# A change to a kernel

A Trainium2 kernel in Tile. Each change is traced through the code before it is run; then its result is given, and at the end why.

## The inputs

From the reference program:

~~~python
kernel_name = 'mk_cond_resid_d2_seqx_r8_4ef627'
~~~

The reference program's inputs, by name, type and shape:

~~~text
x: float32 [64, 32, 512]
itok_B_0_15: int32 [64]
itok_Bx16_0_63: int32 [64, 16]
itok_B_207_1644: int32 [64]
L0_cond_weights: float32 [16, 32, 32]
L1_cond_Wq: float32 [4096, 512]
L1_cond_Wk: float32 [1024, 512]
L1_cond_Wv: float32 [1024, 512]
L1_cond_Wo: float32 [512, 4096]
L1_cond_q_norm_w: float32 [128]
L1_cond_k_norm_w: float32 [128]
L1_cond_k_cache: float32 [64, 32, 8, 128]
L1_cond_v_cache: float32 [64, 32, 8, 128]
~~~

## The kernel

This version passes the check below. Parts that the changes do not touch are left out, as marked.

~~~python
import math
from contextlib import ExitStack
import numpy as np
import concourse.bass as bass
import concourse.tile as tile
from concourse import mybir
from concourse.masks import make_identity
from concourse._compat import with_exitstack
F32 = mybir.dt.float32
I32 = mybir.dt.int32
AF = mybir.ActivationFunctionType
ALU = mybir.AluOpType
AX = mybir.AxisListType
PSUM = bass.MemoryType.PSUM
DRAM = bass.MemoryType.DRAM
P = 128
B, S, HID = 64, 32, 512
D, HQ, HK = 128, 32, 8
REP = HQ // HK
PAGES, PSIZE, NPP = 64, 32, 16
L = NPP * PSIZE
LK = L + S
NCOND = 16
BT = P // S
NT = B // BT
NHH = 2
GH = HK // NHH
QH = GH * REP
KC = HID // P
VC = L // P
THETA = 10000.0
EPS = 1e-6
SCALE = 1.0 / math.sqrt(D)
NEG = -1e30
PSLOT = P // PSIZE
TWO_PI = 2.0 * math.pi
C1 = 6.28125
C2 = float((np.float32(TWO_PI - C1).view(np.uint32) & np.uint32(0xFFFFF000)).view(np.float32))
# ... lines 39 to 47 stand in the diff
    ctx: ExitStack,
    tc: tile.TileContext,
    x: bass.AP,
    cond: bass.AP,
    lens: bass.AP,
    lens_row: bass.AP,
    pages: bass.AP,
    pages_v: bass.AP,
    w_cond: bass.AP,
    wq: bass.AP,
    wk: bass.AP,
    wv: bass.AP,
    wo: bass.AP,
    qn_w: bass.AP,
    kn_w: bass.AP,
    kt: bass.AP,
    vc: bass.AP,
    inv_freq: bass.AP,
    out: bass.AP,
):
    nc = tc.nc
# ... lines 69 to 104 stand in the diff
    sin = const.tile([P, NT, HD], F32, tag="sin", name="sin")
# ... lines 106 to 122 stand in the diff
        nc.vector.scalar_tensor_tensor(red, turns, -C2, red, ALU.mult, ALU.add)
        nc.vector.scalar_tensor_tensor(red, turns, -C3, red, ALU.mult, ALU.add)
        nc.vector.tensor_scalar(red, red, PI_IN, -PI_IN, ALU.min, ALU.max)
        nc.scalar.activation(sin[:, t0:t1, :].rearrange("p t f -> p (t f)"), red, AF.Sin)
        nc.scalar.activation(turns, red, AF.Abs)
        nc.scalar.activation(
            cos[:, t0:t1, :].rearrange("p t f -> p (t f)"),
            turns,
            AF.Sin,
# ... lines 132 to 169 stand in the diff
    v_tab = [
        dram.tile([ZROW + 1, GH * (D + 1)], F32, tag=f"v_tab{hh}", name=f"v_tab{hh}")
        for hh in range(NHH)
    ]
    acc_d = [dram.tile([P, HID], F32, tag=f"acc_d{t}", name=f"acc_d{t}") for t in range(NT)]
    def run(exact):
        with ExitStack() as pools:
            steps_of(exact, pools)
    def steps_of(exact, pools):
        def pool(name, bufs, **kw):
            return pools.enter_context(
                tc.tile_pool(name=f"{name}_{int(exact)}", bufs=bufs, **kw)
            )
        wpool = pool("weights", 1)
        kv = pool("kv", 1 if exact else 2)
        act = pool("act", 2)
        work = pool("work", 2)
        small = pool("small", 4)
        if exact:
# ... lines 189 to 192 left out
        else:
            ps_s = pool("ps_s", 2, space=PSUM)
            ps_o = pool("ps_o", 2, space=PSUM)
            ps_p = pool("ps_p", BT, space=PSUM)
        uid = f"x{int(exact)}"
        v_bufs = [
            wpool.tile([P, VC, GH, D + 1], F32, tag=f"v{i}", name=f"v{i}_{uid}")
            for i in range(2)
        ]
        vn_bufs = [
            wpool.tile([P, GH, D + 1], F32, tag=f"vn{i}", name=f"vn{i}_{uid}")
# ... lines 204 to 210 stand in the diff
                src = wo[(hh * QH + g * REP) * D : (hh * QH + (g + 1) * REP) * D, :]
            else:
                src = (wk if kind == "k" else wv)[:, hh * GH * D : (hh + 1) * GH * D]
            t = wpool.tile(
                [P, 4, 512], F32, tag=f"w{kind}{g}", name=f"w{kind}{g}_{hh}_{uid}"
            )
            wt[kind, hh, g] = t
# ... lines 218 to 226 stand in the diff
                out=w_sel,
                out_offset=None,
                in_=w_cond,
                in_offset=bass.IndirectOffsetOnAxis(ap=cond_idx[:, t : t + 1], axis=0),
            )
            return w_sel
        def load_x(t):
            xt = work.tile([P, HID], F32, tag="acc", name=f"xt_{t}_{uid}", bufs=3)
            nc.sync.dma_start(xt, x[t * P : (t + 1) * P, :])
            return xt, load_cond_weights(t)
        last_k = []
# ... lines 238 to 244 stand in the diff
                    engines=[mybir.EngineType.SP],
                    min_val=0,
                    max_val=PAGES - 1,
                    skip_runtime_bounds_check_because="a block table names pages of the cache",
                )
            for j in range(NPP):
                ins = nc.sync.dma_start(
                    k_raw[:, j, :, :].rearrange("p g r -> p (g r)"),
                    kt[hh, bass.ds(page[j], 1)].rearrange("o d e -> (o d) e"),
                )
            last_k[:] = [ins.ins]
# ... lines 256 to 313 stand in the diff
                st.acc = work.tile([P, HID], F32, tag="acc", name=f"acc_{st.name}", bufs=3)
                nc.sync.dma_start(st.acc, acc_d[t])
                st.x1t = work.tile([P, KC, P], F32, tag="x1t", name=f"x1t_{st.name}", bufs=1)
# ... lines 317 to 332 stand in the diff
            pm = ps_p.tile([P, KC, P], F32, tag="pp", name=f"px1t_{st.name}")
            for c in range(KC):
                nc.tensor.transpose(pm[:, c, :], st.acc[:, c * P : (c + 1) * P], ident)
            st.x1t = work.tile([P, KC, P], F32, tag="x1t", name=f"x1t_{st.name}", bufs=1)
            nc.scalar.copy(st.x1t, pm)
            nc.sync.dma_start(x1t_d[st.t], st.x1t.rearrange("p c q -> p (c q)"))
        def rot_tables(st):
            st.rot = {}
            c, s = cos[:, st.t, :], sin[:, st.t, :]
            for name, w in norm_w.items():
                cw = work.tile(
                    [P, 2, HD],
                    F32,
                    tag=f"cw_{name}",
                    name=f"cw_{name}_{st.name}",
                    bufs=1,
                )
                sw = work.tile(
                    [P, 2, HD],
                    F32,
                    tag=f"sw_{name}",
                    name=f"sw_{name}_{st.name}",
                    bufs=1,
                )
                w1, w2 = w[:, 0:HD], w[:, HD:D]
                nc.gpsimd.tensor_tensor(cw[:, 0, :], w1, c, ALU.mult)
                nc.gpsimd.tensor_tensor(cw[:, 1, :], w2, c, ALU.mult)
                nc.vector.scalar_tensor_tensor(
                    sw[:, 0, :], w2, -1.0, s, ALU.mult, ALU.mult
                )
                nc.gpsimd.tensor_tensor(sw[:, 1, :], w1, s, ALU.mult)
                st.rot[name] = cw, sw
# ... lines 365 to 371 left out
        def norm_rope(st, pp, name, kind):
            cw, sw = st.rot[kind]
            p4 = pp.rearrange("p (h e f) -> p h e f", h=4, e=2)
            sq = work.tile([P, 4, D], F32, tag="w2", name=f"sq_{name}", bufs=1)
            nc.scalar.activation(
                sq.rearrange("p h d -> p (h d)"), pp, AF.Square, scale=1.0 / math.sqrt(D)
            )
            ms = small.tile([P, 4], F32, tag="ms", name=f"ms_{name}")
            nc.vector.tensor_reduce(ms, sq, AX.X, ALU.add)
            nc.vector.tensor_scalar_add(ms, ms, EPS)
            rs = small.tile([P, 4], F32, tag="rs", name=f"rs_{name}")
            nc.gpsimd.tensor_tensor(rs, ms, minus_half, ALU.pow)
            r = work.tile([P, 4, 2, HD], F32, tag="w1", name=f"rope_{name}")
            u = work.tile([P, 4, 2, HD], F32, tag="w2", name=f"ropeu_{name}", bufs=1)
            nc.vector.tensor_tensor(
                r.rearrange("p h e f -> p h (e f)"),
                pp.rearrange("p (h d) -> p h d", h=4),
                cw.rearrange("p e f -> p (e f)").unsqueeze(1).to_broadcast([P, 4, D]),
                ALU.mult,
            )
            for e in range(2):
                nc.vector.tensor_tensor(
                    u[:, :, e, :],
                    p4[:, :, 1 - e, :],
                    sw[:, e, :].unsqueeze(1).to_broadcast([P, 4, HD]),
                    ALU.mult,
                )
            nc.vector.tensor_tensor(r, r, u, ALU.add)
            rd = r.rearrange("p h e f -> p h (e f)")
            nc.vector.tensor_tensor(
                rd, rd, rs.unsqueeze(2).to_broadcast([P, 4, D]), ALU.mult
            )
            return rd
        def transposed(rd, name):
            pt = ps_p.tile([P, 4, P], F32, tag="pp", name=f"pt_{name}")
            for h in range(4):
# ... lines 408 to 414 stand in the diff
        def k_b(st):
            pt = transposed(st.k_rope, f"k_{st.name}")
            st.kn = act.tile([P, GH, P], F32, tag="kn", name=f"kn_{st.name}")
            nc.scalar.copy(st.kn, pt)
        def v_a(st):
            pp = project(st, wt["v", st.hh, 0], f"pp_v_{st.name}")
            st.vn = vn_bufs[st.n % 2]
            nc.scalar.copy(st.vn[:, :, 0:D], pp.rearrange("p (g d) -> p g d", g=GH))
        def q_a(st, g):
            name = f"q_{st.name}_{g}"
            pp = project(st, wt["q", st.hh, g], f"pp_{name}")
            st.qt[g] = norm_rope(st, pp, name, "q")
        def q_b(st, g):
            pt = transposed(st.qt[g], f"q_{st.name}_{g}")
            qt = act.tile([P, BT, REP, S], F32, tag=f"qt{g}", name=f"qt_{st.name}_{g}")
            nc.scalar.copy(
                qt.rearrange("p b h s -> p h b s"),
                pt.rearrange("p h (b s) -> p h b s", b=BT),
            )
            st.qt[g] = qt
        def out_proj(st):
            po = ps_p.tile([P, HID], F32, tag="pp", name=f"pout_{st.name}")
            for i in range(QH):
                nc.tensor.matmul(
                    po,
                    st.ot[:, i, :],
                    wt["o", st.hh, i // 4][:, i % 4, :],
                    start=(i == 0),
                    stop=(i == QH - 1),
                )
            nc.vector.tensor_tensor(st.acc, po, st.acc, ALU.add)
            if st.hh == 0:
# ... lines 447 to 461 stand in the diff
            def __init__(self, st, bt):
                self.st, self.bt = st, bt
                self.n = st.n * BT + bt
                self.name = f"{st.name}_{bt}"
                self.b = st.t * BT + bt
                self.k_raw = load_k(st.hh, self.b)
                self.k, self.pr = {}, {}
            def load_values(self):
                self.v_t = load_v(self.st.hh, self.b)
        def queries(ba, g):
            return ba.st.qt[g][:, ba.bt].rearrange("p h s -> p (h s)")
        def head_keys(ba, g):
            k = work.tile([P, NPP, PSIZE], F32, tag="kh", name=f"kh_{ba.name}_{g}", bufs=4)
            nc.vector.tensor_copy(k, ba.k_raw[:, :, g, :])
            ba.k[g] = k.rearrange("p j r -> p (j r)")
        def scores(ba, g):
            ps = ps_s.tile([P, VC, P], F32, tag="ps", name=f"ps_{ba.name}_{g}")
            for c in range(VC):
                nc.tensor.matmul(
                    ps[:, c, :],
                    ba.k[g][:, c * P : (c + 1) * P],
                    queries(ba, g),
                    start=True,
                    stop=True,
                )
            pr = work.tile([P, VC, P], F32, tag="pr", name=f"pr_{ba.name}_{g}", bufs=3)
            nc.scalar.activation(pr, ps, AF.Exp, scale=SCALE)
            ba.pr[g] = pr
        def new_scores(st):
            ps = ps_p.tile([P, GH, P], F32, tag="pp", name=f"psn_{st.name}")
            for g in range(GH):
                for bt in range(BT):
                    own = slice(bt * S, (bt + 1) * S)
                    nc.tensor.matmul(
                        ps[own, g, :],
                        st.kn[:, g, own],
                        st.qt[g][:, bt].rearrange("p h s -> p (h s)"),
                        start=True,
                        stop=True,
                    )
            st.pn = work.tile([P, GH, P], F32, tag="pn", name=f"pn_{st.name}", bufs=1)
            nc.scalar.activation(st.pn, ps, AF.Exp, scale=SCALE)
        def new_values(st, g0):
            if g0 == 0:
                st.nv = work.tile(
                    [P, BT, GH, D + 1], F32, tag="nv", name=f"nv_{st.name}", bufs=1
                )
            pv = [
                ps_p.tile([P, 2, D + 1], F32, tag="pp", name=f"pnv_{st.name}_{g0}_{bt}")
                for bt in range(BT)
            ]
            for i in range(2):
                for bt in range(BT):
                    own = slice(bt * S, (bt + 1) * S)
                    nc.tensor.matmul(
                        pv[bt][:, i, :],
                        st.pn[own, g0 + i, :],
                        st.vn[own, g0 + i, :],
                        start=True,
                        stop=True,
                    )
            for bt in range(BT):
                nc.scalar.copy(st.nv[:, bt, g0 : g0 + 2, :], pv[bt])
        def values(ba, g):
            if g % 2 == 0:
                ba.po = ps_o.tile([P, 2, D + 1], F32, tag="po", name=f"po_{ba.name}_{g}")
            for c in range(VC):
                nc.tensor.matmul(
                    ba.po[:, g % 2, :],
                    ba.pr[g][:, c, :],
                    ba.v_t[:, c, g, :],
                    start=(c == 0),
                    stop=(c == VC - 1),
                )
            if g == 0:
                ba.o = work.tile([P, GH, D], F32, tag="o", name=f"o_{ba.name}", bufs=1)
            if g % 2:
                both = slice(g - 1, g + 1)
                t = ba.st.nv[:, ba.bt, both, :]
                nc.vector.tensor_tensor(t, ba.po, t, ALU.add)
                rd = rden[:, ba.n, both]
                nc.vector.reciprocal(rd, t[:, :, D])
                nc.vector.tensor_tensor(
                    ba.o[:, both, :],
                    t[:, :, 0:D],
                    rd.unsqueeze(2).to_broadcast([P, 2, D]),
                    ALU.mult,
                )
        def turn(ba):
            nc.vector.transpose(
                ba.st.ot[:, :, ba.bt * S : (ba.bt + 1) * S],
                ba.o.rearrange("p g (j d) -> p (g j) d", d=S),
            )
        def exact_batch(ba, key_no):
            st, bt = ba.st, ba.bt
            ba.load_values()
            vn_b = kv.tile([S, GH, D + 1], F32, tag="vn_b", name=f"vn_b_{ba.name}")
            nc.gpsimd.dma_start(vn_b, st.vn[bt * S : (bt + 1) * S, :, :])
            mask = kv.tile([P, LK], F32, tag="mask", name=f"mask_{ba.name}")
            nc.vector.tensor_scalar(
                mask, key_no, lens_all[:, ba.b : ba.b + 1], NEG, ALU.is_ge, ALU.mult
            )
            for g in range(GH):
                name = f"{ba.name}_{g}"
# ... lines 566 to 570 left out
                nc.tensor.matmul(
                    ps[:, L:LK],
                    q,
                    st.kn[:, g, bt * S : (bt + 1) * S],
# ... lines 575 to 577 left out
                p = work.tile([P, LK], F32, tag="sm", name=f"sm_{name}")
                nm = small.tile([P, 1], F32, tag="nm", name=f"nm_{name}")
                nc.vector.tensor_tensor_reduce(
                    p, ps, mask, -SCALE, 3.0e38, ALU.add, ALU.min, nm
# ... lines 582 to 586 left out
                nc.vector.tensor_scalar(p, p, rd, None, ALU.mult)
                pt = ps_t.tile([P, VC, P], F32, tag="pt", name=f"ppt_{name}")
                for c in range(VC):
                    nc.tensor.transpose(pt[:, c, :], p[:, c * P : (c + 1) * P], ident)
                po = ps_o.tile([P, 2, P], F32, tag="po", name=f"po_{name}")
                nc.tensor.transpose(po[0:S, 1, :], p[:, L:LK], ident)
                pts = work.tile([P, VC + 1, P], F32, tag="pts", name=f"pts_{name}")
                nc.scalar.copy(pts[:, 0:VC, :], pt)
                nc.scalar.copy(pts[0:S, VC, :], po[0:S, 1, :])
                o = po[:, 0, :]
                for c in range(VC):
                    nc.tensor.matmul(
                        o, ba.v_t[:, c, g, 0:D], pts[:, c, :], start=(c == 0), stop=False
                    )
                nc.tensor.matmul(
                    o, vn_b[:, g, 0:D], pts[0:S, VC, :], start=False, stop=True
                )
                nc.vector.tensor_copy(
                    st.ot[:, g * REP : (g + 1) * REP, bt * S : (bt + 1) * S],
                    o.rearrange("p (h s) -> p h s", h=REP),
                )
        steps = [Step(n) for n in range(NHH * NT)]
        x_next = load_x(0)
        if exact:
            nc.gpsimd.memset(vn_bufs[0], 0.0)
            nc.gpsimd.memset(vn_bufs[1], 0.0)
            key_no = wpool.tile([P, LK], F32, tag="key_no", name="key_no")
            key_no_i = work.tile([P, LK], I32, tag="sm", name="key_no_i")
            nc.gpsimd.iota(key_no_i, pattern=[[1, LK]], base=0, channel_multiplier=0)
            nc.vector.tensor_copy(key_no, key_no_i)
            nc.vector.memset(key_no[:, L:LK], -1e9)
            for st in steps:
                if st.t == 0:
                    load_w("k", st.hh)
# ... lines 621 to 628 stand in the diff
                k_b(st)
                v_a(st)
                for g in range(GH):
                    q_a(st, g)
                    q_b(st, g)
                new_ot(st)
                for bt in range(BT):
# ... lines 636 to 695 stand in the diff
                    scores(this, g)
                    if slot == 0:
# ... lines 698 to 709 stand in the diff
                    if g == 1 and turned is not None:
                        turn(turned)
                    if later is not None:
# ... lines 713 to 720 stand in the diff
                if n < NHH * NT * BT:
                    later = Batch(steps[n // BT], n % BT)
        values(*valued)
        turn(turned)
        out_proj(steps[-1])
        rd = rden.rearrange("p n g -> p (n g)")
        good = work.tile([P, NHH * NT * BT * GH], F32, tag="w1", name="good")
        nc.vector.tensor_scalar(good, rd, DEN_LOW, None, ALU.is_ge)
        nc.vector.scalar_tensor_tensor(good, rd, DEN_HIGH, good, ALU.is_le, ALU.mult)
        count = small.tile([P, 1], F32, tag="ms", name="count")
        nc.vector.tensor_reduce(count, good, AX.X, ALU.add)
        ones = small.tile([P, 1], F32, tag="rs", name="ones")
        nc.vector.memset(ones, 1.0)
        pc = ps_p.tile([1, 1], F32, tag="pp", name="pcount")
        nc.tensor.matmul(pc, count, ones, start=True, stop=True)
        nc.vector.tensor_scalar(
            redo, pc, float(P * NHH * NT * BT * GH), None, ALU.not_equal
# ... lines 738 to 743 stand in the diff
def _laid_out(i):
    c = np.ascontiguousarray
    by_token = lambda a: c(np.repeat(a, S).reshape(NT, P).T)
    bt = i["itok_Bx16_0_63"]
    return {
        "x": c(i["x"]).reshape(B * S, HID),
        "cond": by_token(i["itok_B_0_15"]),
        "lens": by_token(i["itok_B_207_1644"]),
        "lens_row": c(i["itok_B_207_1644"]).reshape(1, B),
        "pages": c(bt),
        "pages_v": c(np.repeat(bt.reshape(B * VC, PSLOT), PSIZE, axis=1).T),
        "w_cond": c(i["L0_cond_weights"]).reshape(NCOND * S, S),
# ... lines 756 to 759 left out
        "qn_w": c(i["L1_cond_q_norm_w"]).reshape(1, D),
        "kn_w": c(i["L1_cond_k_norm_w"]).reshape(1, D),
        "kt": c(
            i["L1_cond_k_cache"]
            .reshape(PAGES, PSIZE, NHH, GH, D)
            .transpose(2, 0, 4, 3, 1)
        ).reshape(NHH, PAGES, D, GH * PSIZE),
        "vc": c(i["L1_cond_v_cache"]).reshape(PAGES * PSIZE * NHH, GH * D),
        "inv_freq": (THETA ** (-np.arange(0, D, 2) / D)).astype(np.float32).reshape(1, D // 2),
    }
def kernel(**inputs):
# ... lines 771 to 774 left out
    for name, a in _laid_out({k: np.asarray(v) for k, v in inputs.items()}).items():
        arrays[f"in_{name}_dram"] = a
        args.append(
            nc.dram_tensor(
                f"in_{name}_dram", a.shape, mybir.dt.from_np(a.dtype), kind="ExternalInput"
            ).ap()
        )
    args.append(nc.dram_tensor("out_0_dram", (B * S, HID), F32, kind="ExternalOutput").ap())
# ... lines 783 to 785 left out
    return r.results[0]["out_0_dram"].reshape(B, S, HID)
~~~

## The check

Each version is built for the chip and then run in the instruction-level simulator with its race detector on. The run must end, and the outputs must be finite and agree with the reference within bounds. A version can fail by a data race, a semaphore race, a deadlock, NaN or inf, wrong values, a read of memory that it has not written, or a refusal by the build. The simulator fills memory that was never written with NaN and refuses most reads of bytes that still belong to an earlier tile. Tile gives a tile its slot at its first write; tiles of one tag take their slots in the order in which the code first writes them, while other ready work may be reordered; a deadlock over slots is found when the kernel is built.

## Change 1, to the kernel above

~~~diff
--- before.py
+++ after.py
@@ -39,9 +39,10 @@
 C3 = TWO_PI - C1 - C2
 ROUND = 12582912.0
 PI_IN = 3.1415925
+ZROW = PAGES * PSIZE
+DIRECT = 2 * BT
 PIECES = PAGES * PSIZE // P
-ZROW = PAGES * PSIZE
-DIRECT = BT
+TRIG = 2
 DEN_LOW, DEN_HIGH = 1e-15, 1e15
 @with_exitstack
 def cond_resid_paged_attention_kernel(
@@ -69,36 +70,41 @@
     HD = D // 2
     const = ctx.enter_context(tc.tile_pool(name="const", bufs=1))
     dram = ctx.enter_context(tc.tile_pool(name="dram", bufs=1, space=DRAM))
+    whole = ExitStack()
+    whole.enter_context(
+        tc.manual_schedule(engines={mybir.EngineType.SP, mybir.EngineType.Pool})
+    )
+    opening = ExitStack()
+    opening.enter_context(tc.manual_schedule())
     cond_sb = const.tile([P, NT], I32, tag="cond", name="cond_sb")
     nc.sync.dma_start(cond_sb, cond)
+    lens_sb = const.tile([P, NT], I32, tag="lens", name="lens_sb")
+    nc.scalar.dma_start(lens_sb, lens)
+    freq = const.tile([P, HD], F32, tag="freq", name="freq")
+    nc.scalar.dma_start(freq, inv_freq.partition_broadcast(P))
+    norm_w = {}
+    for name, src in (("q", qn_w), ("k", kn_w)):
+        norm_w[name] = const.tile([P, D], F32, tag=f"norm_{name}", name=f"norm_{name}")
+        nc.scalar.dma_start(norm_w[name], src.partition_broadcast(P))
     pages_sb = const.tile([B, NPP], I32, tag="pages", name="pages_sb")
-    nc.sync.dma_start(pages_sb, pages)
-    pages_v_sb = const.tile([P, B * VC], I32, tag="pages_v", name="pages_v_sb")
-    nc.sync.dma_start(pages_v_sb, pages_v)
-    lens_sb = const.tile([P, NT], I32, tag="lens", name="lens_sb")
-    nc.sync.dma_start(lens_sb, lens)
+    nc.scalar.dma_start(pages_sb, pages)
     lens_all_i = const.tile([P, B], I32, tag="lens_all_i", name="lens_all_i")
-    nc.sync.dma_start(lens_all_i, lens_row.partition_broadcast(P))
+    nc.scalar.dma_start(lens_all_i, lens_row.partition_broadcast(P))
     part_i = const.tile([P, 1], I32, tag="part_i", name="part_i")
     nc.gpsimd.iota(part_i, pattern=[[0, 1]], base=0, channel_multiplier=1)
+    ident = const.tile([P, P], F32, tag="ident", name="ident")
+    make_identity(nc, ident)
     row_i = const.tile([P, 1], I32, tag="row_i", name="row_i")
     nc.vector.tensor_scalar(row_i, part_i, S - 1, None, ALU.bitwise_and)
     row = const.tile([P, 1], F32, tag="row", name="row")
     nc.vector.tensor_copy(row, row_i)
+    cond_idx = const.tile([P, NT], I32, tag="cond_idx", name="cond_idx")
+    nc.vector.tensor_scalar(cond_idx, cond_sb, float(S), row, ALU.mult, ALU.add)
     part = const.tile([P, 1], F32, tag="part", name="part")
     nc.vector.tensor_copy(part, part_i)
-    cond_idx = const.tile([P, NT], I32, tag="cond_idx", name="cond_idx")
-    nc.vector.tensor_scalar(cond_idx, cond_sb, float(S), row, ALU.mult, ALU.add)
-    ident = const.tile([P, P], F32, tag="ident", name="ident")
-    make_identity(nc, ident)
     v_idx = const.tile([P, B, VC], I32, tag="v_idx", name="v_idx")
-    valid = const.tile([P, B, VC], F32, tag="valid", name="valid")
-    v_row = const.tile([P, B * VC], I32, tag="v_row", name="v_row")
-    norm_w = {}
-    for name, src in (("q", qn_w), ("k", kn_w)):
-        w = const.tile([P, D], F32, tag=f"norm_{name}", name=f"norm_{name}")
-        norm_w[name] = w, src
-    freq = const.tile([P, HD], F32, tag="freq", name="freq")
+    valid = const.tile([P, DIRECT, VC], F32, tag="valid", name="valid")
+    v_row = const.tile([P, DIRECT * VC], I32, tag="v_row", name="v_row")
     pos = const.tile([P, NT], F32, tag="pos", name="pos")
     lens_all = const.tile([P, B], F32, tag="lens_all", name="lens_all")
     cos = const.tile([P, NT, HD], F32, tag="cos", name="cos")
@@ -106,17 +112,22 @@
     half_pi = const.tile([P, 1], F32, tag="half_pi", name="half_pi")
     minus_half = const.tile([P, GH], F32, tag="minus_half", name="minus_half")
     rden = const.tile([P, NHH * NT * BT, GH], F32, tag="rden", name="rden")
-    def angles(t0, t1, tmp):
-        n = (t1 - t0) * HD
-        ang, turns, red = (tmp[:, i, 0:n] for i in range(3))
-        for t in range(t0, t1):
-            nc.vector.tensor_scalar(
-                ang[:, (t - t0) * HD : (t - t0 + 1) * HD],
-                freq,
-                pos[:, t : t + 1],
-                None,
-                ALU.mult,
-            )
+    key_no = {}
+    def positions():
+        nc.vector.memset(half_pi, math.pi / 2)
+        nc.vector.memset(minus_half, -0.5)
+        nc.vector.tensor_copy(pos, lens_sb)
+        nc.vector.tensor_scalar(pos, pos, row, None, ALU.add)
+    def angles(t0, tmp):
+        t1 = t0 + TRIG
+        n = TRIG * HD
+        ang, turns, red = (tmp[:, i, :] for i in range(3))
+        nc.vector.tensor_tensor(
+            ang.rearrange("p (t f) -> p t f", f=HD),
+            freq.unsqueeze(1).to_broadcast([P, TRIG, HD]),
+            pos[:, t0:t1].unsqueeze(2).to_broadcast([P, TRIG, HD]),
+            ALU.mult,
+        )
         nc.vector.tensor_scalar(turns, ang, 1.0 / TWO_PI, ROUND, ALU.mult, ALU.add)
         nc.vector.tensor_scalar(turns, turns, ROUND, None, ALU.subtract)
         nc.vector.scalar_tensor_tensor(red, turns, -C1, ang, ALU.mult, ALU.add)
@@ -132,38 +143,34 @@
             bias=half_pi,
             scale=-1.0,
         )
-    def tables_a(tmp):
-        for name in norm_w:
-            w, src = norm_w[name]
-            nc.sync.dma_start(w, src.partition_broadcast(P))
-            norm_w[name] = w
-        nc.sync.dma_start(freq, inv_freq.partition_broadcast(P))
-        nc.vector.memset(half_pi, math.pi / 2)
-        nc.vector.memset(minus_half, -0.5)
-        nc.vector.tensor_copy(pos, lens_sb)
-        nc.vector.tensor_scalar(pos, pos, row, None, ALU.add)
-        angles(0, 1, tmp)
-    def gather_rows(at):
-        nc.vector.tensor_copy(lens_all, lens_all_i)
+    def keys_there(to, n):
         for c in range(VC):
-            key = const.tile([P, 1], F32, tag=f"key{c}", name=f"key{c}")
-            nc.vector.tensor_scalar_add(key, part, float(c * P))
-            nc.vector.tensor_scalar(valid[:, :, c], lens_all, key, None, ALU.is_gt)
+            nc.vector.tensor_scalar(to[:, :, c], lens_all[:, 0:n], key_no[c], None, ALU.is_gt)
+    def cached_rows(pages_at):
         row2 = const.tile([P, 1], F32, tag="row2", name="row2")
         nc.vector.tensor_scalar(row2, row, float(NHH), None, ALU.mult)
         nc.vector.tensor_scalar(
-            v_row, pages_v_sb, float(PSIZE * NHH), row2, ALU.mult, ALU.add
+            v_row,
+            pages_at[:, 0 : DIRECT * VC],
+            float(PSIZE * NHH),
+            row2,
+            ALU.mult,
+            ALU.add,
         )
+        nc.vector.tensor_copy(lens_all, lens_all_i)
+        for c in range(VC):
+            key_no[c] = const.tile([P, 1], F32, tag=f"key{c}", name=f"key{c}")
+            nc.vector.tensor_scalar_add(key_no[c], part, float(c * P))
+        keys_there(valid, DIRECT)
+    def table_rows(pages_at, there, at):
+        keys_there(there.rearrange("p (b c) -> p b c", c=VC), B)
         past = const.tile([P, 1], F32, tag="past", name="past")
         nc.vector.tensor_scalar_add(past, row, -float(ZROW))
-        nc.vector.tensor_scalar(at, pages_v_sb, float(PSIZE), past, ALU.mult, ALU.add)
-        nc.vector.tensor_tensor(at, at, valid.rearrange("p b c -> p (b c)"), ALU.mult)
+        nc.vector.tensor_scalar(at, pages_at, float(PSIZE), past, ALU.mult, ALU.add)
+        nc.vector.tensor_tensor(at, at, there, ALU.mult)
         nc.vector.tensor_scalar_add(
             v_idx.rearrange("p b c -> p (b c)"), at, float(ZROW)
         )
-    def tables_b(kv):
-        for t0, t1 in ((1, NT // 2), (NT // 2, NT)):
-            angles(t0, t1, kv.tile([P, 3, 8 * HD], F32, tag="k_t", name=f"trig{t0}"))
     x1t_d = [
         dram.tile([P, KC * P], F32, tag=f"x1t_d{t}", name=f"x1t_d{t}") for t in range(NT)
     ]
@@ -204,7 +211,7 @@
             for i in range(2)
         ]
         wt = {}
-        def load_w(kind, hh, g=0, eng=None):
+        def load_w(kind, hh, g=0):
             if kind == "q":
                 src = wq[:, (hh * QH + g * REP) * D : (hh * QH + (g + 1) * REP) * D]
             elif kind == "o":
@@ -218,9 +225,9 @@
             if kind == "o" and not exact:
                 src = src.rearrange("(h j p) e -> h p j e", h=REP, p=S)
                 for h in range(REP):
-                    (eng or nc.gpsimd).dma_start(t[h * S : (h + 1) * S, :, :], src[h])
+                    nc.sync.dma_start(t[h * S : (h + 1) * S, :, :], src[h])
                 return
-            (eng or nc.gpsimd).dma_start(t, src.rearrange("(c p) e -> p c e", p=P))
+            nc.sync.dma_start(t, src.rearrange("(c p) e -> p c e", p=P))
         def load_cond_weights(t):
             w_sel = work.tile([P, S], F32, tag="w_sel", name=f"w_sel_{t}_{uid}")
             nc.gpsimd.indirect_dma_start(
@@ -238,7 +245,7 @@
         def load_k(hh, b):
             k_raw = kv.tile([P, NPP, GH, PSIZE], F32, tag="k_t", name=f"k_t_{hh}_{b}_{uid}")
             with ExitStack() as order:
-                if last_k:
+                if exact and last_k:
                     order.enter_context(tc.issue_after(last_k[0]))
                 _, page = nc.values_load_multi_w_load_instructions(
                     pages_sb[b : b + 1, :],
@@ -256,58 +263,54 @@
             return k_raw
         def load_v(hh, b):
             v_t = v_bufs[b % 2]
-            if exact or hh or b >= DIRECT:
+            if not exact and not hh and b < DIRECT:
                 for c in range(VC):
+                    raw = work.tile([P, GH, D], F32, tag="raw", name=f"raw_{b}_{c}")
                     nc.gpsimd.indirect_dma_start(
-                        out=v_t[:, c, :, :].rearrange("p g d -> p (g d)"),
+                        out=raw.rearrange("p g d -> p (g d)"),
                         out_offset=None,
-                        in_=v_tab[hh],
+                        in_=vc,
                         in_offset=bass.IndirectOffsetOnAxis(
-                            ap=v_idx[:, b, c : c + 1], axis=0
+                            ap=v_row[:, b * VC + c : b * VC + c + 1], axis=0
                         ),
                     )
+                    ok = valid[:, b, c : c + 1]
+                    nc.vector.tensor_scalar(v_t[:, c, :, 0:D], raw, ok, None, ALU.mult)
+                    nc.vector.tensor_copy(v_t[:, c, :, D], ok.to_broadcast([P, GH]))
                 return v_t
-            raw = wpool.tile([P, VC, GH * D], F32, tag="wo3", name=f"raw_{b}")
             for c in range(VC):
                 nc.gpsimd.indirect_dma_start(
-                    out=raw[:, c, :],
+                    out=v_t[:, c, :, :].rearrange("p g d -> p (g d)"),
                     out_offset=None,
-                    in_=vc,
-                    in_offset=bass.IndirectOffsetOnAxis(
-                        ap=v_row[:, b * VC + c : b * VC + c + 1], axis=0
-                    ),
-                )
-                ok = valid[:, b, c : c + 1]
-                nc.vector.tensor_scalar(
-                    v_t[:, c, :, 0:D],
-                    raw[:, c, :].rearrange("p (g d) -> p g d", g=GH),
-                    ok,
-                    None,
-                    ALU.mult,
-                )
-                nc.vector.tensor_copy(v_t[:, c, :, D], ok.to_broadcast([P, GH]))
+                    in_=v_tab[hh],
+                    in_offset=bass.IndirectOffsetOnAxis(ap=v_idx[:, b, c : c + 1], axis=0),
+                )
             return v_t
+        staged = []
         def table_piece(hh, i):
-            st = work.tile([P, GH, D + 1], F32, tag="stage", name=f"tab{hh}_{i}", bufs=1)
-            nc.gpsimd.memset(st[:, :, D : D + 1], 1.0)
+            st = work.tile([P, GH, D + 1], F32, tag="raw", name=f"tab{hh}_{i}")
+            nc.vector.memset(st[:, :, D : D + 1], 1.0)
             nc.sync.dma_start(
                 st[:, :, 0:D],
                 vc.rearrange("(p k h) (g d) -> h k p g d", p=P, h=NHH, g=GH)[hh, i],
             )
+            staged.append((hh, i, st))
+        def store_piece():
+            hh, i, st = staged.pop()
             nc.sync.dma_start(
                 v_tab[hh][0:ZROW, :].rearrange("(p k) e -> k p e", p=P)[i],
                 st.rearrange("p g d -> p (g d)"),
             )
-            if i == 0:
-                zeros = work.tile([1, GH * (D + 1)], F32, tag="stage", name=f"zero{hh}", bufs=1)
-                nc.gpsimd.memset(zeros, 0.0)
-                nc.sync.dma_start(v_tab[hh][ZROW : ZROW + 1, :], zeros)
+        def zero_row(hh):
+            zeros = work.tile([1, GH * (D + 1)], F32, tag="raw", name=f"zeros{hh}")
+            nc.vector.memset(zeros, 0.0)
+            nc.sync.dma_start(v_tab[hh][ZROW : ZROW + 1, :], zeros)
         class Step:
             def __init__(self, n):
                 self.n, self.hh, self.t = n, n // NT, n % NT
                 self.name = f"{n}_{uid}"
                 self.qt = {}
-        def x1_a(st):
+        def x1_a(st, mix=True):
             nonlocal x_next
             t = st.t
             if st.hh:
@@ -317,16 +320,19 @@
                 nc.sync.dma_start(st.x1t.rearrange("p c q -> p (c q)"), x1t_d[t])
                 return
             st.acc, w_sel = x_next
-            bd = work.tile([P, P], F32, tag="bd", name=f"bd_{st.name}")
+            st.bd = bd = work.tile([P, P], F32, tag="bd", name=f"bd_{st.name}")
             nc.gpsimd.memset(bd, 0.0)
             for i in range(BT):
                 blk = slice(i * S, (i + 1) * S)
                 nc.vector.tensor_copy(bd[blk, blk], w_sel[blk, :])
+            if mix:
+                x1_c(st)
+            if t + 1 < NT and exact:
+                x_next = load_x(t + 1)
+        def x1_c(st):
             pm = ps_p.tile([P, 512], F32, tag="pp", name=f"pmix_{st.name}")
-            nc.tensor.matmul(pm, bd, st.acc, start=True, stop=True)
+            nc.tensor.matmul(pm, st.bd, st.acc, start=True, stop=True)
             nc.vector.tensor_tensor(st.acc, pm, st.acc, ALU.add)
-            if t + 1 < NT and (exact or t == 0):
-                x_next = load_x(t + 1)
         def x1_b(st):
             if st.hh:
                 return
@@ -408,7 +414,8 @@
                 nc.tensor.transpose(pt[:, h, :], rd[:, h, :], ident)
             return pt
         def k_a(st):
-            rot_tables(st)
+            if st.n or exact:
+                rot_tables(st)
             name = f"k_{st.name}"
             pp = project(st, wt["k", st.hh, 0], f"pp_{name}")
             st.k_rope = norm_rope(st, pp, name, "k")
@@ -447,15 +454,6 @@
                 nc.sync.dma_start(acc_d[st.t], st.acc)
             else:
                 nc.sync.dma_start(out[st.t * P : (st.t + 1) * P, :], st.acc)
-            if st.t == NT - 1 and st.hh + 1 < NHH:
-                for g in range(GH):
-                    load_w("o", st.hh + 1, g)
-        def next_half(st):
-            if st.t == NT - 1 and st.hh + 1 < NHH:
-                load_w("k", st.hh + 1)
-                load_w("v", st.hh + 1)
-                for g in range(GH):
-                    load_w("q", st.hh + 1, g)
         def new_ot(st):
             st.ot = act.tile([P, QH, P], F32, tag="ot", name=f"ot_{st.name}", bufs=1)
         class Batch:
@@ -621,8 +619,7 @@
                     load_w("v", st.hh)
                     for g in range(GH):
                         load_w("q", st.hh, g)
-                        if st.hh == 0:
-                            load_w("o", st.hh, g)
+                        load_w("o", st.hh, g)
                 x1_a(st)
                 x1_b(st)
                 k_a(st)
@@ -636,60 +633,91 @@
                     exact_batch(Batch(st, bt), key_no)
                 out_proj(st)
             return
-        load_w("k", 0, eng=nc.scalar)
-        load_w("v", 0, eng=nc.scalar)
-        for g in range(GH):
-            load_w("q", 0, g, eng=nc.scalar)
-        x1_a(steps[0])
-        x1_b(steps[0])
-        trig0 = kv.tile([P, 3, HD], F32, tag="k_t", name="trig0")
-        tables_a(trig0)
-        k_a(steps[0])
-        v_a(steps[0])
-        for i in range(2):
-            nc.vector.memset(vn_bufs[i][:, :, D : D + 1], 1.0)
-        k_b(steps[0])
-        q_a(steps[0], 0)
-        gather_rows(work.tile([P, B * VC], F32, tag="pr", name="at", bufs=3))
-        batch = Batch(steps[0], 0)
-        for g in range(GH):
-            head_keys(batch, g)
+        first, second = steps[0:2]
+        load_w("q", 0, 0)
+        load_w("k", 0)
+        load_w("v", 0)
+        batch = Batch(first, 0)
+        load_w("q", 0, 1)
+        load_w("q", 0, 2)
+        x_second = load_x(1)
+        load_w("q", 0, 3)
+        later = Batch(first, 1)
+        pages_at = work.tile([P, B * VC], I32, tag="pr", name="pages_at", bufs=3)
+        nc.scalar.dma_start(pages_at, pages_v)
+        positions()
+        x1_a(first, mix=False)
+        trig = work.tile([P, 3, TRIG * HD], F32, tag="trig", name="trig0", bufs=1)
+        angles(0, trig)
+        x1_c(first)
+        x1_b(first)
+        rot_tables(first)
+        nc.vector.memset(vn_bufs[0][:, :, D : D + 1], 1.0)
+        nc.vector.memset(vn_bufs[1][:, :, D : D + 1], 1.0)
+        q_a(first, 0)
+        cached_rows(pages_at)
+        k_a(first)
         batch.load_values()
-        later = Batch(steps[0], 1)
-        tables_b(kv)
-        for g in range(GH - 1):
-            load_w("o", 0, g, eng=nc.scalar)
-        for g in range(1, GH):
-            q_a(steps[0], g)
-            q_b(steps[0], g - 1)
-        q_b(steps[0], GH - 1)
+        head_keys(batch, 0)
+        head_keys(batch, 1)
+        v_a(first)
+        q_a(first, 1)
+        head_keys(batch, 2)
+        head_keys(batch, 3)
+        q_b(first, 0)
+        q_a(first, 2)
+        k_b(first)
+        rows_at = work.tile([P, 2, B * VC], F32, tag="pr", name="rows_at", bufs=3)
+        table_rows(pages_at, rows_at[:, 0, :], rows_at[:, 1, :])
+        scores(batch, 0)
+        q_b(first, 1)
+        later.load_values()
+        q_a(first, 3)
+        scores(batch, 1)
+        values(batch, 0)
+        x_next = x_second
+        x1_a(second)
+        q_b(first, 2)
+        scores(batch, 2)
+        x1_b(second)
+        head_keys(later, 0)
+        head_keys(later, 1)
+        v_a(second)
+        q_b(first, 3)
+        scores(batch, 3)
+        new_scores(first)
+        new_values(first, 0)
+        values(batch, 1)
+        new_values(first, 2)
+        head_keys(later, 2)
+        head_keys(later, 3)
+        values(batch, 2)
+        opening.close()
         def pieces(st):
-            return {
-                0: lambda: x1_a(st),
-                2: lambda: x1_b(st),
-                4: lambda: k_a(st),
-                5: lambda: v_a(st),
-                6: lambda: q_a(st, 0),
-                7: lambda: k_b(st),
-                8: lambda: q_a(st, 1),
-                9: lambda: q_b(st, 0),
-                10: lambda: q_a(st, 2),
-                11: lambda: q_b(st, 1),
-                12: lambda: q_a(st, 3),
-                13: lambda: q_b(st, 2),
-                15: lambda: q_b(st, 3),
+            do = {
+                0: (x1_a,),
+                2: (x1_b,),
+                4: (k_a, (q_a, 0)),
+                5: ((q_a, 1),),
+                6: (v_a, k_b, (q_b, 0)),
+                8: ((q_a, 2), (q_b, 1)),
+                10: ((q_a, 3), (q_b, 2)),
+                13: ((q_b, 3),),
             }
-        for i in range(PIECES):
-            table_piece(0, i)
-        valued = turned = None
+            if st is second:
+                do[6] = (k_b, (q_b, 0))
+            return do
+        valued, turned = (batch, GH - 1), batch
+        new_ot(first)
+        batch, later = later, Batch(first, 2)
+        x_next = load_x(2)
+        i_table = 0
         for st in steps:
-            new_ot(st)
-            fill = pieces(steps[st.n + 1]) if st.n + 1 < len(steps) else {}
-            next_half(st)
-            if st.n in range(4, 12):
-                table_piece(1, 2 * (st.n - 4))
-                table_piece(1, 2 * (st.n - 4) + 1)
-            for bt in range(BT):
+            if st.n:
+                new_ot(st)
+            ahead = steps[st.n + 1] if st.n + 1 < len(steps) else None
+            fill = pieces(ahead) if ahead else {}
+            for bt in range(0 if st.n else 1, BT):
                 this = batch
                 for g in range(GH):
                     slot = bt * GH + g
@@ -698,12 +726,38 @@
                         new_scores(st)
                     if slot in (1, 2):
                         new_values(st, 2 * (slot - 1))
-                    if slot == 3 and st.n:
+                    for piece in fill.get(slot, ()):
+                        if isinstance(piece, tuple):
+                            piece[0](ahead, piece[1])
+                        else:
+                            piece(ahead)
+                    if slot == 3:
                         out_proj(steps[st.n - 1])
-                    if slot == 6 and st.n + 2 < NT:
+                        if st.n < NT // TRIG:
+                            tmp = work.tile(
+                                [P, 3, TRIG * HD], F32, tag="trig", name=f"trig{st.n}", bufs=1
+                            )
+                            angles(st.n * TRIG, tmp)
+                    if slot == 6 and 0 < st.n and st.n + 2 < NT:
                         x_next = load_x(st.n + 2)
-                    if slot in fill:
-                        fill[slot]()
+                    for i in range(len(staged)):
+                        store_piece()
+                    if st.n < 2 and i_table < PIECES and g != 2:
+                        table_piece(0, i_table)
+                        i_table += 1
+                    if 4 <= st.n < 12 and slot in (5, 9):
+                        table_piece(1, 2 * (st.n - 4) + slot // 8)
+                    if st.n in (1, 12) and slot == 11:
+                        zero_row(st.n // 12)
+                    if st.n in (0, NT) and slot in (12, 13, 14, 15):
+                        load_w("o", st.hh, slot - 12)
+                    if st.t == NT - 2 and st.hh + 1 < NHH:
+                        if slot == 11:
+                            load_w("k", st.hh + 1)
+                            load_w("v", st.hh + 1)
+                        if slot in (12, 13):
+                            for i in range(2):
+                                load_w("q", st.hh + 1, 2 * (slot - 12) + i)
                     if valued is not None:
                         values(*valued)
                     valued = this, g
@@ -713,8 +767,6 @@
                         head_keys(later, g)
                         if g == 2:
                             later.load_values()
-                            if later.n == DIRECT - 1:
-                                load_w("o", 0, GH - 1)
                 turned = this
                 batch, later = later, None
                 n = st.n * BT + bt + 2
@@ -738,6 +790,7 @@
         )
     redo = const.tile([1, 1], I32, tag="redo", name="redo")
     run(False)
+    whole.close()
     again = nc.values_load(redo[0:1, 0:1])
     with tc.If(again > 0):
         run(True)
~~~

### Trace

1. The diff in order.
 - Constants: `DIRECT` goes from 4 to 8; `TRIG = 2` is new.
 - Opening: `whole` fixes the order of SP and Pool, `opening` that of all engines; small loads move to the ACT queue. `valid` and `v_row` shrink to `DIRECT`; `pages_v_sb` goes.
 - Angles come two tokens-tiles at a time; `tables_a`, `tables_b` and `gather_rows` become `positions`, `cached_rows` and `table_rows`.
 - `load_w` uses SP only; `load_k` keeps `issue_after` only when exact.
 - `load_v`: direct rows pass through work tag `raw` (2 slots) instead of `wo3`. `table_piece` and `store_piece` are split, with `zero_row`, also on `raw`.
 - `x1_a` splits off `x1_c`; `k_a` skips `rot_tables` for step 0.
 - `next_half` goes; weight loads move to slots of the main loop.
 - A new opening sequence, a new `pieces` table, and step 0 entered at bt 1. `whole.close()` comes before the exact run.

2. Definitions first. `cached_rows` fills the outer dict `key_no` and `lens_all` before `table_rows` calls `keys_there(..., B)`. The exact branch assigns its own local `key_no`, which does not touch the outer one. `norm_w` now holds tiles, as `rot_tables` reads them. `half_pi`, `minus_half` and `pos` come from `positions()`, ahead of `angles(0, trig)` and the first `pow`. In `pages_at[:, 0 : DIRECT * VC]` there are 32 columns, and `v_row` is 32 wide. `valid[:, b, c]` is read only under `b < DIRECT`. All new reads have a writer.

3. Angles: does each step have its cos and sin? `angles(0)` covers t 0 and 1. In the loop, slot 3 of step n runs `angles(2n)` for n = 1..7, since step 0 begins at slot 4. Step 1 writes t 2, 3; `k_a` of step 2 follows at slot 4. Step 7 writes 14, 15. Covered.

4. Which work does entering at slot 4 skip? Slots 0 to 3 of step 0 would do, among other things, scores and values of batch 0, `new_scores`, `new_values`, step 1's `x1_a` and `x1_b`, and the head keys and `load_values` of batch 1. The opening does each by name. `values(batch, 3)` remains through `valued = (batch, GH - 1)`, and `turned = batch` is turned at slot 5, after `new_ot(first)`. `v_a(second)` ran in the opening, and `do[6]` omits it. Nothing is lost or doubled.

5. Tag `w1` has two slots. In the opening, q0 and k take both; `q_a(first, 1)` writes a third tile while `q_b(first, 0)`, which frees q0, stands later. Does fixed order lock? DVE stops at q1's `r`. PE has only q1's projection, then q0's transposes. Those need `ident`, finished `rd` of q0 and a `pp` slot; of four, q1 holds one. Neither waits for the stopped DVE instruction, so q0 is released and DVE goes on.
 `q_a(first, 2)` then waits for k, freed by `k_b`. PE runs q2's projection and k's transposes, again independent of the blocked write. ACT's square for q2 precedes the `kn` copy, but needs only `u` of q1 gone, which DVE has done by then. `q_a(first, 3)` follows `q_b(first, 1)`. The loop repeats the shape at slot 5 (q1 waits for `k_b` at slot 6), with PE, DVE and ACT free to reorder. No cycle.

6. Tag `pr`, three slots: pages_at, rows_at, pr0, pr1, pr2, pr3. pr1 needs pages_at, last read by `table_rows`, which precedes. pr2 needs rows_at, likewise. pr3 needs pr0, read by `values(batch, 0)`, which precedes. Then batch 1's first needs pr1, after `values(batch, 1)`. `rows_at` is 2·256·4 = 2048 bytes, equal to a `pr` tile.
 Tag `kh`, four: later 0 and 1 follow scores 0 to 2; later 2 and 3 follow scores 3. `x1t`, one: `x1_b(second)` follows `q_a(first, 3)`, the last projection of step 0. These close.

7. `acc`, three slots: x0, x1, then x2 after the opening. x3 comes at slot 6 of step 1, after `out_proj(steps[0])` at slot 3. At step 15, slot 0, step 16's acc needs 13's slot, freed at step 14. SP in program order never meets a load whose release stands behind it. `k_t`: batch n+2 is loaded at the end of batch n, whose head keys ran a batch earlier.

8. The table: is `v_tab[0]` whole before batch 8? Pieces skip g 2. Step 0 makes 9; step 1 makes 3, 3, then the sixteenth at slot 8, stored at slot 9. `zero_row(0)` is at slot 11. Batch 8's `load_values` is at slot 14 of step 1. For half 1, slots 5 and 9 of steps 4..11 give `slot // 8` = 0 and 1, 16 pieces; the zero row is at step 12, long before batch 64. The DRAM tile orders gather after stores.
 Tag `raw`: a piece is stored one slot later and before the four gathers of g 2, so two slots serve SP and Pool. Gather c waits for DVE's read of c-2, which depends on no later Pool work.

9. Weights. `o` of half 0 loads at slots 12..15 of step 0; first use is slot 3 of step 1. Step 16 loads half 1's `o` after `out_proj(steps[15])` at slot 3. At step 14, k and v reload at slot 11 after `k_a` (4) and `v_a` (6) of step 15; q reloads at 12 and 13 after `q_a` 3 at slot 10. Step 16 is prepared during step 15. Right halves throughout.

10. Space in bytes per partition, non-exact, small tiles taken as 32: const 14560; weights pool 81920 + 16512 + 4160 = 102592; kv 16384; act 28672. Work: acc 6144, x1t 2048, bd 1024, w_sel 256, w1 4096, w2 2048, kh 8192, pr 6144, pn 2048, nv 8256, o 2048, cw and sw 2048, raw 4160, trig 1536, which is 50048. Small 256. Sum 212512. The Trainium skill's SBUF page gives about 208 KiB usable. It fits by about 300, with growth of 800 over the passing version; unseen lines could add little tiles, so this is the thinnest margin. PSUM: 2 + 2 + 4 banks, eight.

11. Operands. The angle product takes two broadcast SBUF inputs on DVE from partition 0. Vector memsets replace Pool ones at the same places. PSUM is read by DVE and ACT only. DMA queues carry no cast or transpose: `pages_at` is I32 like `pages_v`. No illegal operand.

12. The exact run: `load_w("o", ...)` now runs at t 0 for both halves, after the prior `out_proj`; the schedule contexts are closed by then. `v_t` comes from `v_tab`, complete by that point.

13. Weighing: no certain fault was found. The riskiest new access is q1's write into the full `w1` tag under fixed order, closed by PE reaching `q_b(first, 0)` without DVE. Space is the remaining doubt. The forecast is a pass.

Verdict before the run: it passes the check (chance of passing: 76 in 100).

### Result

The version passed the check. It also gave the right result on a Trainium2 chip.

## Why change 1 passed

A near version read memory that it had not written, or went out of bounds:

~~~text
RuntimeError: Attempt to read data for sbuf tensor sin_99 (id: 25) accessed memory that's uninitialized
~~~

From that version to this one:

~~~diff
--- before.py
+++ after.py
@@ -698,8 +698,7 @@
                 0: (x1_a,),
                 2: (x1_b,),
-                3: (k_a,),
-                4: (k_b, (q_a, 0)),
+                4: (k_a, (q_a, 0)),
                 5: ((q_a, 1),),
-                6: (v_a, (q_b, 0)),
+                6: (v_a, k_b, (q_b, 0)),
                 8: ((q_a, 2), (q_b, 1)),
                 10: ((q_a, 3), (q_b, 2)),
@@ -707,5 +706,4 @@
             }
             if st is second:
-                do[4] = (k_a, (q_a, 0))
                 do[6] = (k_b, (q_b, 0))
             return do
~~~

The tightest read is `rot_tables` of step 2, which reads `cos` and `sin` at `st.t` 2. `angles` for 2 and 3 is called at slot 3 of step 1 (`if slot == 3:`), and within a slot the `fill` pieces come before that call. Now `4: (k_a, (q_a, 0))` puts the reader one slot after the writer.

The near version had `3: (k_a,)`. At slot 3 of step 1 its `k_a` was written ahead of `angles(st.n * TRIG, tmp)`, so the read had no earlier write to depend on. Tile derives dependencies from the access history in code order. That gives the message: `sin_99` read uninitialized; likely the reader is the `sw[:, 0, :]` instruction, since the other reader of `sin`, `sw[:, 1, :]`, stands on Pool behind two reads of `cos`, which was as unwritten.

Only this step was exposed. `angles(0, trig)` covers 0 and 1; step 1 fills 2 and 3, step 2 fills 4 and 5, and 4 is first read in step 3. The near version put `k_a` of `second` at slot 4 with `do[4] = (k_a, (q_a, 0))`, because step 0 enters there; its entry, 1, was already filled. The rule comes from the code and the message.

The trace in hindsight. The forecast was right. Step 3 decided it: "Step 1 writes t 2, 3; `k_a` of step 2 follows at slot 4" names exactly the pair that failed in the near version, though it leaves out that pieces precede `angles` within a slot. Step 13 ranked the `w1` tag as riskiest, where the near run points to `sin`.

The counts recompute: 9 pieces in step 0, the sixteenth at slot 8 of step 1, 212512 bytes with about 300 spare, growth 800.

Step 5 rests on the left-out `project` and, with step 7, on an assumed meaning of `manual_schedule`; step 10 on unseen lines. The pass settles their doubts about deadlock and space for this build; the chip run also gave the right result.

To carry over. When table filling is spread over a software-pipelined loop, find the first step that reads each entry and check that the filling call stands before that read in code order, also within the same slot.
